# A change to a kernel

A Trainium2 kernel in raw Bass. Each change is traced through the code before it is run; then its result is given, and at the end why.

## The inputs

From the reference program:

~~~python
kernel_name = 'mk_adaln_ffn_d1_seqx_r4_ede8f9'
_drawn_inputs = setup_inputs
def setup_inputs(seed: int=0):
    np.random.seed(seed)
    _w = jnp.asarray
    def _rec_inputs():
        import jax
        import jax.numpy as jnp
        _rk = jax.random.key(seed)
        x = -0.000125 + 0.9999 * jax.random.normal(jax.random.fold_in(_rk, 1), (32, 256, 256), jnp.float32)
        _lenS = 256 - jax.random.randint(jax.random.fold_in(_rk, 7), (32,), 0, max(1, 256 // 4) + 1, jnp.int32)
        _lenS2 = 256 - jax.random.randint(jax.random.fold_in(_rk, 8), (32,), 0, max(1, 256 // 4) + 1, jnp.int32)
        cond_1024 = 0.00513981 + 1.0024 * jax.random.normal(jax.random.fold_in(_rk, 11), (32, 256), jnp.float32)
        return (x, cond_1024)
    x, cond_1024 = _rec_inputs()
    def _L0_cond_setup():
        import jax, jax.numpy as jnp
        import numpy as np
        IN_FEATURES = 256
        OUT_FEATURES = 256
        BATCH = 32
        SEQ = 256
        EPS = 1e-08
        key = jax.random.key(seed)
        k1, k2, k3 = jax.random.split(key, 3)
        Efou = jax.random.normal(k1, (BATCH, SEQ, IN_FEATURES), dtype=jnp.float32)
        y = jax.random.normal(k2, (BATCH, IN_FEATURES), dtype=jnp.float32)
        weight = jax.random.normal(k3, (IN_FEATURES, OUT_FEATURES), dtype=jnp.float32)
        return {'Efou': Efou, 'y': y, 'weight': weight}
    _L0_cond_all = _L0_cond_setup()
    _L0_cond_in = {k: v for k, v in _L0_cond_all.items() if k in ('weight',)}
    del _L0_cond_all
    def _L0_ffn_setup():
        import jax, jax.numpy as jnp
        import numpy as np
        B, S, D = (4, 512, 256)
        EXP = 4
        H = EXP * D
        E = 8
        TOP_K = 2
        key = jax.random.key(seed)
        ks = jax.random.split(key, 8)
        scale1 = 1.0 / np.sqrt(D)
        scale2 = 1.0 / np.sqrt(H)
        x = jax.random.normal(ks[0], (B, S, D), dtype=jnp.float32)
        W1 = jax.random.uniform(ks[1], (E, D, H), jnp.float32, -scale1, scale1)
        b1 = jax.random.uniform(ks[2], (E, H), jnp.float32, -scale1, scale1)
        W2 = jax.random.uniform(ks[3], (E, H, D), jnp.float32, -scale2, scale2)
        b2 = jax.random.uniform(ks[4], (E, D), jnp.float32, -scale2, scale2)
        Wr = jax.random.uniform(ks[5], (D, E), jnp.float32, -scale1, scale1)
        br = jax.random.uniform(ks[6], (E,), jnp.float32, -scale1, scale1)
        return {'input_emb': x, 'W1': W1, 'b1': b1, 'W2': W2, 'b2': b2, 'Wr': Wr, 'br': br}
    _L0_ffn_all = _L0_ffn_setup()
    _L0_ffn_in = {k: v for k, v in _L0_ffn_all.items() if k in ('W1', 'b1', 'W2', 'b2', 'Wr', 'br')}
    del _L0_ffn_all
    return {'x': x, 'cond_1024': cond_1024, 'L0_cond_weight': _L0_cond_in['weight'], 'L0_ffn_W1': _L0_ffn_in['W1'], 'L0_ffn_b1': _L0_ffn_in['b1'], 'L0_ffn_W2': _L0_ffn_in['W2'], 'L0_ffn_b2': _L0_ffn_in['b2'], 'L0_ffn_Wr': _L0_ffn_in['Wr'], 'L0_ffn_br': _L0_ffn_in['br']}
def setup_inputs(seed=0):
    import zlib
    import numpy as np
    out = dict(_drawn_inputs(seed))
    spreads = {}
    factors = {'L0_ffn_b1': 5.447, 'L0_ffn_b2': 4.419}
    for name, (base, spread) in spreads.items():
        noise = np.random.default_rng([zlib.crc32(name.encode()), seed]).standard_normal(out[name].shape)
        drawn = base * np.exp(spread * noise) if base else spread * noise
        out[name] = jnp.asarray(drawn.astype(out[name].dtype))
    for name, factor in factors.items():
        out[name] = (out[name] * factor).astype(out[name].dtype)
    return out
~~~

## The kernel

This version passes the check below. Parts that the changes do not touch are left out, as marked.

~~~python
import concourse.bass as bass
from concourse import mybir
from contextlib import ExitStack
def bass_adaln_moe_ffn(
    nc: bass.Bass,
    x: bass.AP,
    xT: bass.AP,
    condT: bass.AP,
    w: bass.AP,
    wT: bass.AP,
    wr: bass.AP,
    br: bass.AP,
    experts: bass.AP,
    b1: bass.AP,
    b2: bass.AP,
    slot_weight: bass.AP,
    out: bass.AP,
):
    f32 = mybir.dt.float32
    f32r = mybir.dt.float32r
    bf16 = mybir.dt.bfloat16
    i32 = mybir.dt.int32
    ALU = mybir.AluOpType
    ACT = mybir.ActivationFunctionType
    AX = mybir.AxisListType
    ds = bass.ds
    P = 128
    T, D = x.shape
    DC = D // P
    B = condT.shape[2]
    S = T // B
    ST = S // P
    NT = T // P
    E = br.shape[0]
    HC = b1.shape[2]
    NQ = experts.shape[1]
    CQ = HC // NQ
    QW = experts.shape[3]
    W1Q = DC * CQ * P
    TOPK = 2
    Q = (out.shape[0] - T) // P
    TB = Q * P
    MAXB = (TOPK * T + E * (TB - 1)) // TB
    NSC = MAXB * Q
    NJ = -(-T // TB)
    ZW = D + E
    EPS = 1e-8
    LAG = 2
    NHP = 2
    NHX = 4
    U = 8
    XG = 2
    NX = 4
    GT = U * ST
    NG = NT // GT
    NR = 21
    JW = 2 * E * 2
    TG = P // JW
    NTG = NT // TG
    HOT = 4
    INIT = 8
    z_rows = nc.dram_tensor("z_rows", (T + TB, ZW), f32, kind="Internal").ap()
    d_rows = nc.dram_tensor("d_rows", (B, ZW), f32, kind="Internal").ap()
    ctx = ExitStack()
    with ctx:
        def sb(name, shape, dt, stack=ctx):
            return stack.enter_context(nc.sbuf_tensor(name, shape, dt))
        def sem(name):
            return ctx.enter_context(nc.semaphore(name))
# ... lines 70 to 76 left out
        b2_all = sb("b2_all", [P, E, D], f32)
        ident = sb("ident", [P, P], f32)
        zero = sb("zero", [P, ZW], f32)
        raw = [sb(f"raw{k}", [P, QW], f32) for k in range(NQ)]
        cond_sb = sb("cond_sb", [P, DC, B], f32)
        ys = sb("ys", [P, DC, B], f32)
        ys2 = sb("ys2", [P, DC, B], f32)
        w_sb = sb("w_sb", [P, DC, D], f32)
        wT_sb = sb("wT_sb", [P, DC, D], f32)
        w2_sb = sb("w2_sb", [P, DC, D], f32)
        wr_sb = sb("wr_sb", [P, DC, E], f32)
        v = sb("v", [P, DC, B], f32)
        root = sb("root", [P, DC, B], f32)
        exp_tables = sb("exp_tables", [P, 1], f32)
        rough = sb("rough", [P, DC, B], f32)
        fix = sb("fix", [P, DC, B], f32)
        dT = sb("dT", [P, DC, B], f32)
        dwr = sb("dwr", [P, DC, B, E], f32)
        m_all = sb("m_all", [P, 2, DC, B * E], f32r)
        d_sb = sb("d_sb", [B, ZW], f32)
        br_rep = sb("br_rep", [P, E], f32)
        logit = sb("logit", [P, GT, E], f32)
        tie = sb("tie", [P, GT, E], f32)
        top = sb("top", [P, GT], f32)
        inv = sb("inv", [P, GT], f32)
        prob = sb("prob", [P, NT, E], f32)
        first = sb("first", [P, NT, E], f32)
        second = sb("second", [P, NT, E], f32)
        kept = sb("kept", [P, GT, E], f32)
        prefer = sb("prefer", [P, E], f32)
        chosen = sb("chosen", [P, E, NT], bf16)
        before = sb("before", [P, P], bf16)
# ... lines 109 to 131 left out
        z_all = sb("z_all", [P, NT, ZW], f32)
        stage_a = ExitStack()
        d_rep = sb("d_rep", [P, B, ZW], f32, stage_a)
        x_buf = sb("x_buf", [P, U // XG, DC, XG * S], f32, stage_a)
        x_s = [sb(f"x_s{u}", [P, DC, S], f32, stage_a) for u in range(2)]
        x_hi = [sb(f"x_hi{u}", [P, DC, S], f32r, stage_a) for u in range(NX)]
        x_lo = [sb(f"x_lo{u}", [P, DC, S], f32r, stage_a) for u in range(NX)]
        w_m = [sb(f"w_m{u}", [P, 2, DC, ZW], f32r, stage_a) for u in range(2)]
# ... lines 140 to 149 left out
        rank = sb("rank", [P, NT, E], f32, stage_r)
        mine = [sb(f"mine{k}", [P, NT, E], f32, stage_r) for k in range(TOPK)]
        hot = sb("hot", [P, TOPK, NT, 2, E, 2], bf16, stage_r)
# ... lines 153 to 168 left out
        psum = ctx.enter_context(nc.psum_tensor("psum", [P, 8, 512], f32))
        bank = [psum[:, i, :] for i in range(8)]
        d_ps, dr_ps = bank[0], bank[1]
        m_ps = [bank[2 + c] for c in range(DC)]
        z_ps = [psum[:, 4 + ST * u:4 + ST * (u + 1), 0:ZW] for u in range(2)]
        rank_ps, total_ps, table_ps, col_ps = bank[0], bank[1], bank[2], bank[3]
        BG = 512 // P
        part_ps = [bank[4 + i] for i in range(NTG // BG)]
# ... lines 177 to 190 left out
        s_drow = sem("s_drow")
        s_dst = sem("s_dst")
        s_drep = [sem(f"s_drep{g}") for g in range(NG)]
# ... lines 194 to 196 left out
        s_xhi = sem("s_xhi")
        s_xlo = sem("s_xlo")
        s_wm = sem("s_wm")
        s_zps = sem("s_zps")
        s_z = sem("s_z")
        s_route = sem("s_route")
        s_exp = sem("s_exp")
        s_chosen = sem("s_chosen")
        s_routed = sem("s_routed")
        s_zst = sem("s_zst")
        s_init = sem("s_init")
        s_rank = sem("s_rank")
        s_place = sem("s_place")
# ... lines 210 to 226 left out
        s_idxg = sem("s_idxg")
# ... lines 228 to 242 left out
        N_CONST = 17
        N_INPUTS = 4
        N_BIAS = 4
        N_BLOCKS = 4
        def blocks_of(eng):
            eng.wait_ge(s_blocks, N_BLOCKS)
            return eng.value_load(n_blocks[0:1, 0:1], min_val=2, max_val=MAXB)
        def last_of(eng):
            return eng.value_load(n_blocks[0:1, 1:2], min_val=1, max_val=MAXB - 1)
        def expert_of(eng, b):
            return eng.value_load(block_expert[0:1, ds(b, 1)], min_val=0, max_val=E - 1)
        block = ctx.enter_context(nc.Block())
        @block.sync
        def _(sp):
            sp.dma_start(cond_sb[:], condT).then_inc(s_in, 16)
            sp.dma_start(w_sb[:], w.rearrange("(c p) o -> p c o", p=P)).then_inc(s_in, 16)
            sp.dma_start(wT_sb[:], wT.rearrange("(c p) i -> p c i", p=P)).then_inc(s_in, 16)
            sp.dma_start(wr_sb[:], wr.rearrange("(c p) e -> p c e", p=P)).then_inc(s_in, 16)
            for g in range(U // XG):
                sp.dma_start(x_buf[:, g], xT[:, :, g * XG * S:(g + 1) * XG * S]).then_inc(s_x[g], 16)
            def copy_x(i):
                rows = T // INIT
                sp.dma_start(out[ds(i * rows, rows), :], x[ds(i * rows, rows), :]).then_inc(s_init, 16)
            def store_z(g):
                sp.wait_ge(s_routed, g + 1)
                sp.dma_start(z_rows[ds(g * GT * P, GT * P), :].rearrange("(n p) z -> p n z", p=P),
                             z_all[:, ds(g * GT, GT), :]).then_inc(s_zst, 16)
            def load_weights(e, k):
                sp.dma_start(raw[k][:], experts[e, k]).then_inc(s_raw[k], 16)
            def load_x(i):
                for g in range(U // XG):
                    sp.wait_ge(s_xs, ((i - 1) * U + (g + 1) * XG) * DC)
                    sp.dma_start(x_buf[:, g], xT[:, :, ds((i * U + g * XG) * S, XG * S)]).then_inc(s_x[g], 16)
            copy_x(0)
            sp.dma_start(br_rep[:], br.rearrange("(a e) -> a e", a=1).to_broadcast([P, E])).then_inc(s_bias, 16)
            sp.dma_start(weight_j[:], slot_weight).then_inc(s_bias, 16)
            sp.wait_ge(s_drow, 2)
            sp.dma_start(d_rows, d_sb[:]).then_inc(s_dst, 16)
            sp.wait_ge(s_dst, 16)
            def load_d(g):
                sp.dma_start(d_rep[:, g * U:(g + 1) * U, :].rearrange("p b z -> p (b z)"),
                             d_rows[g * U:(g + 1) * U, :].rearrange("(a b) z -> a (b z)", a=1)
                             .to_broadcast([P, U * ZW])).then_inc(s_drep[g], 16)
            for g in range(2):
                load_d(g)
# ... lines 288 to 318 left out
        def _(pool):
# ... lines 320 to 332 left out
            pool.affine_select(out=before[:], in_=before[:], compare_op=ALU.is_ge, fill=1.0, base=0,
                               pattern=[[-1, P]], channel_multiplier=1).then_inc(s_const, 1)
            pool.iota(prefer[:], pattern=[[-1, E]], base=E, channel_multiplier=0, **exact).then_inc(s_const, 1)
            pool.iota(steps[:], pattern=[[TB, NJ]], base=0, channel_multiplier=0, **exact).then_inc(s_const, 1)
            pool.iota(blocks[:], pattern=[[1, MAXB + 1]], base=0, channel_multiplier=0, **exact).then_inc(s_const, 1)
# ... lines 338 to 344 left out
                pool.dma_start(out[T + q * P:T + (q + 1) * P, :], zero[:, 0:D]).then_inc(s_put, 16)
            def x_lo_of(u, b):
                pool.wait_ge(s_xhi, b + 1)
                pool.tensor_tensor(out=x_lo[u % NX][:], in0=x_s[u % 2][:], in1=x_hi[u % NX][:].bitcast(f32),
                                   op=ALU.subtract).then_inc(s_xlo, 1)
            def router_columns(u, b, fresh):
                if not fresh:
                    pool.wait_ge(s_zps, b - 1)
                pool.tensor_copy(w_m[u % 2][:, :, :, D:ZW], m_all[:, :, :, ds(b * E, E)]).then_inc(s_wm, 1)
            pool.wait_ge(s_w, 6 * DC)
            for u in range(U):
# ... lines 356 to 362 left out
            for g in range(NTG):
                pool.tensor_scalar(col_hot[:, g, :], iota_col[:], col_j[:, g:g + 1], weight_j[:, g:g + 1],
                                   ALU.is_equal, ALU.mult).then_inc(s_colhot, 1)
            n = blocks_of(pool)
            pool.wait_ge(s_idx, 2)
            def gather(b, copied, count, constant):
                pool.tensor_copy(idx_get[:], idx_all[:, ds(b * Q, Q)]).then_inc(copied, 1)
                pool.wait_ge(*constant)
                pool.wait_ge(copied, count)
                for q in range(Q):
                    pool.indirect_dma_start(
                        out=z_row[:, q, :], out_offset=None, in_=z_rows,
                        in_offset=bass.IndirectOffsetOnAxis(ap=idx_get[:, q:q + 1], axis=0)).then_inc(s_get, 16)
            def row_free(b):
                pool.wait_ge(s_zt, b + 1)
                pool.wait_ge(s_rnext, b + 1)
            def scatter_add(b):
                pool.tensor_copy(idx_put[:], idx_all[:, ds(b * Q, Q)]).then_inc(s_idxp, 1)
                pool.wait_ge(s_init, INIT * 16)
                pool.wait_ge(s_idxp, b + 1)
                for q in range(Q):
                    pool.indirect_dma_start(
                        out=out, out_offset=bass.IndirectOffsetOnAxis(ap=idx_put[:, q:q + 1], axis=0),
                        in_=y[:, q, :], in_offset=None, compute_op=ALU.add).then_inc(s_put, 16)
            rows_stored = (s_zst, (NG + Q) * 16)
            gather(0, s_idxg0, 1, rows_stored)
            row_free(0)
            gather(1, s_idxg0, 2, rows_stored)
            with pool.Fori(1, n) as b:
                row_free(b)
                gather(b + 1, s_idxg, b, (s_routed, NG))
                pool.wait_ge(s_y, b * Q)
                pool.wait_ge(s_put, b * (16 * Q))
                scatter_add(b - 1)
# ... lines 397 to 404 left out
        def _(act):
            act.wait_ge(s_v, 1)
            act.activation(root[:], v[:], ACT.Sqrt).then_inc(s_root, 1)
            act.activation(exp_tables[:], v[:, 0, 0:1], ACT.Exp).then_inc(s_tables, 1)
            def x_hi_of(u, i, b):
                if u % XG == 0:
                    act.wait_ge(s_x[u // XG], (i + 1) * 16)
                for c in range(DC):
                    act.activation(x_s[u % 2][:, c, :], x_buf[:, u // XG, c, (u % XG) * S:(u % XG + 1) * S],
                                   ACT.Copy, scale=ys[:, c, ds(b, 1)]).then_inc(s_xs, 1)
                act.wait_ge(s_xs, (b + 1) * DC)
                act.activation(x_hi[u % NX][:], x_s[u % 2][:], ACT.Copy).then_inc(s_xhi, 1)
            def softmax_exp(g):
                act.wait_ge(s_route, g * NR + 3)
                act.activation(prob[:, ds(g * GT, GT), :], logit[:], ACT.Exp).then_inc(s_exp, 1)
            act.wait_ge(s_ys, 1)
            for u in range(U):
                if u >= NX:
                    act.wait_ge(s_zps, u - NX + 1)
                if u >= 2:
                    act.wait_ge(s_xlo, u - 1)
                x_hi_of(u, 0, u)
            with act.Fori(1, NG) as i:
                for u in range(U):
                    act.wait_ge(s_zps, i * U + u - NX + 1)
                    act.wait_ge(s_xlo, i * U + u - 1)
                    x_hi_of(u, i, i * U + u)
                    if u == 5:
                        softmax_exp(i - 1)
            softmax_exp(NG - 1)
            for k in range(TOPK):
                act.wait_ge(s_hot, 2 * (k + 1))
                act.activation(hot[:, k, :, 1], hot[:, k, :, 0], ACT.Copy, scale=row_no[:, 0:1]).then_inc(s_hot2, 1)
            act.wait_ge(s_colps, 1)
            act.activation(col_j[:], col_ps[:, 0:NTG], ACT.Copy).then_inc(s_colj, 1)
            for i in range(NTG // BG):
                act.wait_ge(s_part, (i + 1) * BG)
                act.activation(partial[:, i * 512:(i + 1) * 512], part_ps[i], ACT.Copy).then_inc(s_psb, 1)
            n = blocks_of(act)
            act.wait_ge(s_bias, N_BIAS * 16)
            def weights_hi(b, k, e, fresh):
                act.wait_ge(s_raw[k], e * 16 + 16)
                if not fresh:
                    act.wait_ge(s_h2, (b - 1) * HC + (k + 1) * CQ)
                act.activation(w_hi[k][:], raw[k][:], ACT.Copy).then_inc(s_whi, 1)
            def z_hi_of(b, fresh):
                act.wait_ge(s_zt, b + 1)
                if not fresh:
                    act.wait_ge(s_h1, b * HC)
                for c in range(DC):
                    act.activation(z_hi[:, c, :], zt_ps[c][:, 0:TB], ACT.Copy).then_inc(s_zhi, 1)
# ... lines 456 to 486 left out
        def _(dve):
            done = {}
            def step(ins, s):
                done[s.name] = done.get(s.name, 0) + 1
                ins.then_inc(s, 1)
                dve.wait_ge(s, done[s.name])
# ... lines 493 to 512 left out
            dve.tensor_tensor(out=dwr[:], in0=dT[:].unsqueeze(3).to_broadcast([P, DC, B, E]),
                              in1=wr_sb[:].unsqueeze(2).to_broadcast([P, DC, B, E]), op=ALU.mult).then_inc(s_d, 1)
            dve.wait_ge(s_dr, 1)
            dve.wait_ge(s_const, N_CONST)
            for c in range(DC):
                dve.tensor_copy(d_sb[:, c * P:(c + 1) * P], dr_ps[0:B, c * P:(c + 1) * P]).then_inc(s_drow, 1)
            dve.wait_ge(s_m, 1)
            for c in range(DC):
                dve.tensor_copy(m_all[:, 0, c, :], m_ps[c][:, 0:B * E]).then_inc(s_w, 1)
            dve.wait_ge(s_w, 5 * DC)
            for c in range(DC):
                dve.tensor_tensor(out=m_all[:, 1, c, :], in0=m_ps[c][:, 0:B * E],
                                  in1=m_all[:, 0, c, :].bitcast(f32), op=ALU.subtract).then_inc(s_w, 1)
            dve.wait_ge(s_w, 6 * DC)
            def z_of(u, b):
                dve.wait_ge(s_zps, b + 1)
                dve.tensor_tensor(out=z_all[:, ds(b * ST, ST), :], in0=z_ps[u % 2],
                                  in1=d_rep[:, ds(b, 1), :].to_broadcast([P, ST, ZW]), op=ALU.mult).then_inc(s_z, 1)
            def over_e(a):
                return a[:].unsqueeze(2).to_broadcast([P, GT, E])
            def route(u, g):
                tiles = ds(g * GT, GT)
                p_g, first_g, second_g = prob[:, tiles, :], first[:, tiles, :], second[:, tiles, :]
                prefer_g = prefer[:].unsqueeze(1).to_broadcast([P, GT, E])
                def step(n, ins):
                    ins.then_inc(s_route, 1)
                    dve.wait_ge(s_route, g * NR + n)
                if u == 0:
                    dve.wait_ge(s_z, (g + 1) * U)
                    step(1, dve.tensor_tensor(out=logit[:], in0=z_all[:, tiles, D:ZW],
                                              in1=br_rep[:].unsqueeze(1).to_broadcast([P, GT, E]), op=ALU.add))
                    step(2, dve.tensor_reduce(top[:], logit[:], AX.X, ALU.max))
                    step(3, dve.tensor_tensor(out=logit[:], in0=logit[:], in1=over_e(top), op=ALU.subtract))
                if u == 3:
                    dve.wait_ge(s_exp, g + 1)
                    step(4, dve.tensor_reduce(top[:], p_g, AX.X, ALU.add))
                    step(5, dve.reciprocal(inv[:], top[:]))
                    step(6, dve.tensor_tensor(out=p_g, in0=p_g, in1=over_e(inv), op=ALU.mult))
                if u == 4:
                    step(7, dve.tensor_reduce(top[:], p_g, AX.X, ALU.max))
                    step(8, dve.tensor_tensor(out=tie[:], in0=p_g, in1=over_e(top), op=ALU.is_equal))
                    step(9, dve.tensor_tensor(out=tie[:], in0=tie[:], in1=prefer_g, op=ALU.mult))
                    step(10, dve.tensor_reduce(top[:], tie[:], AX.X, ALU.max))
                if u == 5:
                    step(11, dve.tensor_tensor(out=first_g, in0=tie[:], in1=over_e(top), op=ALU.is_equal))
                    step(12, dve.scalar_tensor_tensor(out=logit[:], in0=first_g, scalar=-4.0, in1=p_g,
                                                      op0=ALU.mult, op1=ALU.add))
                    step(13, dve.tensor_reduce(top[:], logit[:], AX.X, ALU.max))
                    step(14, dve.tensor_tensor(out=tie[:], in0=logit[:], in1=over_e(top), op=ALU.is_equal))
                if u == 6:
                    step(15, dve.tensor_tensor(out=tie[:], in0=tie[:], in1=prefer_g, op=ALU.mult))
                    step(16, dve.tensor_reduce(top[:], tie[:], AX.X, ALU.max))
                    step(17, dve.tensor_tensor(out=second_g, in0=tie[:], in1=over_e(top), op=ALU.is_equal))
                    step(18, dve.tensor_tensor(out=tie[:], in0=first_g, in1=second_g, op=ALU.add))
                    dve.tensor_copy(chosen[:, :, tiles].rearrange("p e n -> p n e"), tie[:]).then_inc(s_chosen, 1)
                if u == 7:
                    step(19, dve.tensor_tensor(out=kept[:], in0=p_g, in1=tie[:], op=ALU.mult))
                    step(20, dve.tensor_reduce(top[:], kept[:], AX.X, ALU.add))
                    step(21, dve.reciprocal(inv[:], top[:]))
                    dve.tensor_tensor(out=z_all[:, tiles, D:ZW], in0=kept[:], in1=over_e(inv),
                                      op=ALU.mult).then_inc(s_routed, 1)
            dve.wait_ge(s_drep[0], 16)
            for u in range(U):
                z_of(u, u)
            dve.wait_ge(s_bias, 2 * 16)
            dve.wait_ge(s_drep[1], 16)
            for u in range(U):
                z_of(u, U + u)
                route(u, 0)
            for g in range(2, NG):
                dve.wait_ge(s_drep[g], 16)
            with dve.Fori(2, NG) as i:
                for u in range(U):
                    z_of(u, i * U + u)
                    route(u, i - 1)
            for u in range(U):
                route(u, NG - 1)
            def e_major(a):
                return a[:, 0:E * NT].rearrange("p (e n) -> p e n", e=E)
            def by_tile(a):
                return a[:, 0:E * NT].rearrange("p (e n) -> p n e", e=E)
            dve.wait_ge(s_zps, NT // ST)
            step(dve.memset(seen[:, 0:1], 0.0), s_place)
            dve.wait_ge(s_rank, 2)
# ... lines 597 to 602 left out
            dve.tensor_single_scalar(col_i[:], seen_i[:], P.bit_length() - 1,
                                     op=ALU.logical_shift_right).then_inc(s_place, 1)
            done[s_place.name] += 1
            step(dve.tensor_tensor(out=rank[:], in0=by_tile(rank_ps),
                                   in1=by_tile(rest_i), op=ALU.add), s_place)
            for k, best in enumerate((first, second)):
                step(dve.tensor_tensor(out=mine[k][:], in0=best[:], in1=rank[:], op=ALU.mult), s_place)
                step(dve.tensor_reduce(place[:, k, :], mine[k][:], AX.X, ALU.add), s_place)
            step(dve.tensor_scalar(over[:], place[:], float(P), None, ALU.is_ge), s_place)
            step(dve.scalar_tensor_tensor(out=row[:], in0=over[:], scalar=-float(P), in1=place[:],
                                          op0=ALU.mult, op1=ALU.add), s_place)
            for k, best in enumerate((first, second)):
                dve.tensor_tensor(out=hot[:, k, :, 0, :, 1], in0=best[:],
                                  in1=over[:, k, :].unsqueeze(2).to_broadcast([P, NT, E]), op=ALU.mult).then_inc(s_hot, 1)
                dve.wait_ge(s_hot, 2 * k + 1)
                dve.tensor_tensor(out=hot[:, k, :, 0, :, 0], in0=best[:], in1=hot[:, k, :, 0, :, 1],
                                  op=ALU.subtract).then_inc(s_hot, 1)
            step(dve.tensor_tensor(out=count_e[:], in0=seen[:, 1:E * NT + 1].rearrange("p (e n) -> p e n", e=E)[:, :, NT - 1],
                                   in1=start_e, op=ALU.subtract), s_place)
# ... lines 622 to 626 left out
            dve.tensor_copy(n_blocks[:, 0:1], nb_end[:, E - 1:E]).then_inc(s_blocks, 1)
            dve.tensor_scalar(n_blocks[:, 1:2], nb_end[:, E - 1:E], -1.0, None, ALU.add).then_inc(s_blocks, 1)
            step(dve.tensor_tensor(out=past[:], in0=blocks[:].unsqueeze(2).to_broadcast([P, MAXB + 1, E]),
                                   in1=nb_end[:].unsqueeze(1).to_broadcast([P, MAXB + 1, E]), op=ALU.is_ge), s_place)
            step(dve.tensor_reduce(ended[:], past[:], AX.X, ALU.add), s_place)
            dve.tensor_scalar(block_expert[:], ended[:], float(E - 1), None, ALU.min).then_inc(s_blocks, 1)
            for k in range(NQ):
                dve.memset(began[:, k:k + 1], 0.0).then_inc(s_wlo, 1)
# ... lines 635 to 655 left out
            def weights_lo(b, k):
                dve.wait_ge(s_whi, b * NQ + k + 1)
                dve.tensor_tensor(out=w_lo[k][:], in0=raw[k][:], in1=w_hi[k][:].bitcast(f32),
                                  op=ALU.subtract).then_inc(s_wlo, 1)
            def z_lo_of(b):
                for c in range(DC):
                    dve.wait_ge(s_zhi, b * DC + c + 1)
                    dve.tensor_tensor(out=z_lo[:, c, :], in0=zt_ps[c][:, 0:TB], in1=z_hi[:, c, :].bitcast(f32),
                                      op=ALU.subtract).then_inc(s_zlo, 1)
            def take_weights(b, fresh):
                e = expert_of(dve, b)
                dve.wait_ge(s_get, (b + 1) * (16 * Q))
                if not fresh:
                    dve.wait_ge(s_rcur, b)
                dve.tensor_copy(r_next[:], z_row[:, :, ds(e + D, 1)].rearrange("p q a -> p (q a)")).then_inc(s_rnext, 1)
            def y_of(b):
                dve.wait_ge(s_h2, (b + 1) * HC)
                dve.wait_ge(s_b2r, (b + 1) * Q)
                dve.wait_ge(s_put, (b + 1) * (16 * Q))
                for q in range(Q):
                    dve.scalar_tensor_tensor(out=y[:, q, :], in0=y_ps[q][:, 0:D], scalar=r_cur[:, q:q + 1],
                                             in1=b2_r[:, q, :], op0=ALU.mult, op1=ALU.add).then_inc(s_y, 1)
            def weights_of_block(b, fresh):
                dve.wait_ge(s_rnext, b + 1)
                if not fresh:
                    dve.wait_ge(s_y, b * Q)
                dve.tensor_copy(r_cur[:], r_next[:]).then_inc(s_rcur, 1)
# ... lines 683 to 714 left out
        def _(pe):
            pe.wait_ge(s_ys, 3)
            for oc in range(DC):
                for c in range(DC):
                    ins = pe.matmul(d_ps[:, oc * B:(oc + 1) * B], w2_sb[:, c, oc * P:(oc + 1) * P], ys2[:, c, :],
                                    start=(c == 0), stop=(c == DC - 1))
            ins.then_inc(s_sum, 1)
            pe.wait_ge(s_d, 5)
            pe.wait_ge(s_const, N_CONST)
            for c in range(DC):
                ins = pe.transpose(dr_ps[0:B, c * P:(c + 1) * P], dT[:, c, :], ident[:])
            ins.then_inc(s_dr, 1)
            pe.wait_ge(s_d, 6)
            for ic in range(DC):
                for c in range(DC):
                    ins = pe.matmul(m_ps[ic][:, 0:B * E], wT_sb[:, c, ic * P:(ic + 1) * P],
                                    dwr[:, c, :, :].rearrange("p b e -> p (b e)"), start=(c == 0), stop=(c == DC - 1))
            ins.then_inc(s_m, 1)
            def project(u, b):
                pe.wait_ge(s_xlo, b + 1)
                pe.wait_ge(s_wm, b + 1)
                for j in range(ST):
                    t = slice(j * P, (j + 1) * P)
                    for c in range(DC):
                        zp = z_ps[u % 2][:, j, :]
                        pe.matmul(zp, x_hi[u % NX][:, c, t], w_m[u % 2][:, 0, c, :], start=(c == 0), stop=False)
                        pe.matmul(zp, x_hi[u % NX][:, c, t], w_m[u % 2][:, 1, c, :], start=False, stop=False)
                        ins = pe.matmul(zp, x_lo[u % NX][:, c, t], w_m[u % 2][:, 0, c, :], start=False,
                                        stop=(c == DC - 1))
                ins.then_inc(s_zps, 1)
            pe.wait_ge(s_w, 6 * DC)
            for u in range(U):
                if u >= 2:
                    pe.wait_ge(s_z, u - 1)
                project(u, u)
            with pe.Fori(1, NG) as i:
                for u in range(U):
                    pe.wait_ge(s_z, i * U + u - 1)
                    project(u, i * U + u)
            pe.wait_ge(s_chosen, NG)
            chosen_all = chosen[:].rearrange("p e n -> p (e n)")
            pe.matmul(rank_ps[:, 0:NT * E], before[:], chosen_all, start=True, stop=True).then_inc(s_rank, 1)
            pe.matmul(total_ps[:, 0:NT * E], ones_bf[:], chosen_all, start=True, stop=True).then_inc(s_rank, 1)
            pe.wait_ge(s_colof, 4)
            for g in range(NTG):
                ins = pe.matmul(col_ps[:, g:g + 1],
                                col_of[:, g * TG:(g + 1) * TG].rearrange("p t s e o -> p (t s e o)"),
                                ident_bf[:, 0:1], start=True, stop=True)
            ins.then_inc(s_colps, 1)
            pe.wait_ge(s_hot2, TOPK)
            for g in range(NTG):
# ... lines 766 to 780 left out
            def transpose_z(b):
                pe.wait_ge(s_get, (b + 1) * (16 * Q))
                for c in range(DC):
                    for q in range(Q):
                        ins = pe.transpose(zt_ps[c][:, q * P:(q + 1) * P], z_row[:, q, c * P:(c + 1) * P], ident[:])
                ins.then_inc(s_zt, 1)
            def w1(part, c, dc):
                o = dc * CQ * P + (c % CQ) * P
                return part[c // CQ][:, o:o + P]
            def w2(part, c):
                o = W1Q + (c % CQ) * D
                return part[c // CQ][:, o:o + D]
# ... lines 793 to 805 left out
            def second_product(b, c, fresh):
                pe.wait_ge(s_hlo, b * HC + c + 1)
                if c == 0 and not fresh:
                    pe.wait_ge(s_y, b * Q)
                for q in range(Q):
                    hi = h_hi[c % NHX][:, q * P:(q + 1) * P]
                    lo = h_lo[c % NHX][:, q * P:(q + 1) * P]
                    yp = y_ps[q][:, 0:D]
                    pe.matmul(yp, hi, w2(w_hi, c), start=(c == 0), stop=False)
                    pe.matmul(yp, hi, w2(w_lo, c), start=False, stop=False)
                    ins = pe.matmul(yp, lo, w2(w_hi, c), start=False, stop=(c == HC - 1))
                ins.then_inc(s_h2, 1)
            def block_of_pe(b, fresh):
                for c in range(HC):
                    if c == HC - 1:
                        transpose_z(b + 1)
                    first_product(b, c, fresh)
                    if c >= LAG:
                        second_product(b, c - LAG, fresh)
                for c in range(HC - LAG, HC):
                    second_product(b, c, fresh)
# ... lines 827 to 830 left out
def kernel(**inputs):
# ... lines 832 to 835 left out
    P = 128
    Q = 3
    a = {k: _np.asarray(v) for k, v in inputs.items()}
    x = a["x"]
    B, S, D = x.shape
    w = a["L0_cond_weight"]
    W1, W2 = a["L0_ffn_W1"], a["L0_ffn_W2"]
    E, _, H = W1.shape
    HC, DC, NQ = H // P, D // P, 4
# ... lines 845 to 858 left out
    NT = B * S // P
    JW = 4 * E
# ... lines 861 to 865 left out
    args = [nc.dram_tensor(k, v.shape, _mybir.dt.from_np(v.dtype), kind="ExternalInput").ap()
            for k, v in arrays.items()]
    out = nc.dram_tensor("out", (B * S + Q * P, D), _mybir.dt.from_np(x.dtype), kind="ExternalOutput").ap()
# ... lines 869 to 872 left out
~~~

## The check

Each version is built for the chip and then run in the instruction-level simulator with its race detector on. The run must end, and the outputs must be finite and agree with the reference within bounds. A version can fail by a data race, a semaphore race, a deadlock, NaN or inf, wrong values, a read of memory that it has not written, or a refusal by the build. The simulator fills memory that was never written with NaN and refuses most reads of bytes that still belong to an earlier tile.

## Change 1, to the kernel above

~~~diff
--- before.py
+++ after.py
@@ -50,10 +50,12 @@
     NHX = 4
     U = 8
     XG = 2
+    NS = 4
     NX = 4
     GT = U * ST
     NG = NT // GT
-    NR = 21
+    N_BEST = 10
+    N_NEXT = 12
     JW = 2 * E * 2
     TG = P // JW
     NTG = NT // TG
@@ -77,13 +79,16 @@
         b2_all = sb("b2_all", [P, E, D], f32)
         ident = sb("ident", [P, P], f32)
         zero = sb("zero", [P, ZW], f32)
+        start = ExitStack()
+        w_sb = sb("w_sb", [P, DC, D], f32, start)
+        wT_sb = sb("wT_sb", [P, DC, D], f32, start)
+        w2_sb = sb("w2_sb", [P, DC, D], f32, start)
+        dwr = sb("dwr", [P, DC, B, E], f32, start)
+        start.close()
         raw = [sb(f"raw{k}", [P, QW], f32) for k in range(NQ)]
         cond_sb = sb("cond_sb", [P, DC, B], f32)
         ys = sb("ys", [P, DC, B], f32)
         ys2 = sb("ys2", [P, DC, B], f32)
-        w_sb = sb("w_sb", [P, DC, D], f32)
-        wT_sb = sb("wT_sb", [P, DC, D], f32)
-        w2_sb = sb("w2_sb", [P, DC, D], f32)
         wr_sb = sb("wr_sb", [P, DC, E], f32)
         v = sb("v", [P, DC, B], f32)
         root = sb("root", [P, DC, B], f32)
@@ -91,7 +96,6 @@
         rough = sb("rough", [P, DC, B], f32)
         fix = sb("fix", [P, DC, B], f32)
         dT = sb("dT", [P, DC, B], f32)
-        dwr = sb("dwr", [P, DC, B, E], f32)
         m_all = sb("m_all", [P, 2, DC, B * E], f32r)
         d_sb = sb("d_sb", [B, ZW], f32)
         br_rep = sb("br_rep", [P, E], f32)
@@ -99,6 +103,12 @@
         tie = sb("tie", [P, GT, E], f32)
         top = sb("top", [P, GT], f32)
         inv = sb("inv", [P, GT], f32)
+        best = sb("best", [P, GT], f32)
+        rest = sb("rest", [P, GT, E], f32)
+        tie2 = sb("tie2", [P, GT, E], f32)
+        top2 = sb("top2", [P, GT], f32)
+        inv2 = sb("inv2", [P, GT], f32)
+        both = sb("both", [P, GT, E], f32)
         prob = sb("prob", [P, NT, E], f32)
         first = sb("first", [P, NT, E], f32)
         second = sb("second", [P, NT, E], f32)
@@ -133,7 +143,7 @@
         stage_a = ExitStack()
         d_rep = sb("d_rep", [P, B, ZW], f32, stage_a)
         x_buf = sb("x_buf", [P, U // XG, DC, XG * S], f32, stage_a)
-        x_s = [sb(f"x_s{u}", [P, DC, S], f32, stage_a) for u in range(2)]
+        x_s = [sb(f"x_s{u}", [P, DC, S], f32, stage_a) for u in range(NS)]
         x_hi = [sb(f"x_hi{u}", [P, DC, S], f32r, stage_a) for u in range(NX)]
         x_lo = [sb(f"x_lo{u}", [P, DC, S], f32r, stage_a) for u in range(NX)]
         w_m = [sb(f"w_m{u}", [P, 2, DC, ZW], f32r, stage_a) for u in range(2)]
@@ -170,7 +180,8 @@
         bank = [psum[:, i, :] for i in range(8)]
         d_ps, dr_ps = bank[0], bank[1]
         m_ps = [bank[2 + c] for c in range(DC)]
-        z_ps = [psum[:, 4 + ST * u:4 + ST * (u + 1), 0:ZW] for u in range(2)]
+        NZ = 8 // ST
+        z_ps = [psum[:, (4 + ST * u) % 8:(4 + ST * u) % 8 + ST, 0:ZW] for u in range(NZ)]
         rank_ps, total_ps, table_ps, col_ps = bank[0], bank[1], bank[2], bank[3]
         BG = 512 // P
         part_ps = [bank[4 + i] for i in range(NTG // BG)]
@@ -199,10 +210,10 @@
         s_wm = sem("s_wm")
         s_zps = sem("s_zps")
         s_z = sem("s_z")
-        s_route = sem("s_route")
+        s_best = sem("s_best")
+        s_next = sem("s_next")
         s_exp = sem("s_exp")
         s_chosen = sem("s_chosen")
-        s_routed = sem("s_routed")
         s_zst = sem("s_zst")
         s_init = sem("s_init")
         s_rank = sem("s_rank")
@@ -264,7 +275,7 @@
                 rows = T // INIT
                 sp.dma_start(out[ds(i * rows, rows), :], x[ds(i * rows, rows), :]).then_inc(s_init, 16)
             def store_z(g):
-                sp.wait_ge(s_routed, g + 1)
+                sp.wait_ge(s_next, (g + 1) * N_NEXT)
                 sp.dma_start(z_rows[ds(g * GT * P, GT * P), :].rearrange("(n p) z -> p n z", p=P),
                              z_all[:, ds(g * GT, GT), :]).then_inc(s_zst, 16)
             def load_weights(e, k):
@@ -345,7 +356,7 @@
                 pool.dma_start(out[T + q * P:T + (q + 1) * P, :], zero[:, 0:D]).then_inc(s_put, 16)
             def x_lo_of(u, b):
                 pool.wait_ge(s_xhi, b + 1)
-                pool.tensor_tensor(out=x_lo[u % NX][:], in0=x_s[u % 2][:], in1=x_hi[u % NX][:].bitcast(f32),
+                pool.tensor_tensor(out=x_lo[u % NX][:], in0=x_s[u % NS][:], in1=x_hi[u % NX][:].bitcast(f32),
                                    op=ALU.subtract).then_inc(s_xlo, 1)
             def router_columns(u, b, fresh):
                 if not fresh:
@@ -390,7 +401,7 @@
             gather(1, s_idxg0, 2, rows_stored)
             with pool.Fori(1, n) as b:
                 row_free(b)
-                gather(b + 1, s_idxg, b, (s_routed, NG))
+                gather(b + 1, s_idxg, b, (s_next, NG * N_NEXT))
                 pool.wait_ge(s_y, b * Q)
                 pool.wait_ge(s_put, b * (16 * Q))
                 scatter_add(b - 1)
@@ -406,31 +417,37 @@
             act.wait_ge(s_v, 1)
             act.activation(root[:], v[:], ACT.Sqrt).then_inc(s_root, 1)
             act.activation(exp_tables[:], v[:, 0, 0:1], ACT.Exp).then_inc(s_tables, 1)
-            def x_hi_of(u, i, b):
+            def x_s_of(u, i, b):
                 if u % XG == 0:
                     act.wait_ge(s_x[u // XG], (i + 1) * 16)
                 for c in range(DC):
-                    act.activation(x_s[u % 2][:, c, :], x_buf[:, u // XG, c, (u % XG) * S:(u % XG + 1) * S],
+                    act.activation(x_s[u % NS][:, c, :], x_buf[:, u // XG, c, (u % XG) * S:(u % XG + 1) * S],
                                    ACT.Copy, scale=ys[:, c, ds(b, 1)]).then_inc(s_xs, 1)
+            def x_hi_of(u, b):
                 act.wait_ge(s_xs, (b + 1) * DC)
-                act.activation(x_hi[u % NX][:], x_s[u % 2][:], ACT.Copy).then_inc(s_xhi, 1)
+                act.activation(x_hi[u % NX][:], x_s[u % NS][:], ACT.Copy).then_inc(s_xhi, 1)
             def softmax_exp(g):
-                act.wait_ge(s_route, g * NR + 3)
+                act.wait_ge(s_best, g * N_BEST + 3)
                 act.activation(prob[:, ds(g * GT, GT), :], logit[:], ACT.Exp).then_inc(s_exp, 1)
             act.wait_ge(s_ys, 1)
             for u in range(U):
-                if u >= NX:
-                    act.wait_ge(s_zps, u - NX + 1)
-                if u >= 2:
-                    act.wait_ge(s_xlo, u - 1)
-                x_hi_of(u, 0, u)
+                if u >= NS:
+                    act.wait_ge(s_xlo, u - NS + 1)
+                x_s_of(u, 0, u)
+                if u > NX:
+                    act.wait_ge(s_zps, u - NX)
+                if u >= 1:
+                    x_hi_of(u - 1, u - 1)
             with act.Fori(1, NG) as i:
                 for u in range(U):
-                    act.wait_ge(s_zps, i * U + u - NX + 1)
-                    act.wait_ge(s_xlo, i * U + u - 1)
-                    x_hi_of(u, i, i * U + u)
-                    if u == 5:
+                    act.wait_ge(s_xlo, i * U + u - NS + 1)
+                    x_s_of(u, i, i * U + u)
+                    act.wait_ge(s_zps, i * U + u - NX)
+                    x_hi_of((u - 1) % U, i * U + u - 1)
+                    if u == 6:
                         softmax_exp(i - 1)
+            act.wait_ge(s_zps, NG * U - NX)
+            x_hi_of(U - 1, NG * U - 1)
             softmax_exp(NG - 1)
             for k in range(TOPK):
                 act.wait_ge(s_hot, 2 * (k + 1))
@@ -526,67 +543,97 @@
             dve.wait_ge(s_w, 6 * DC)
             def z_of(u, b):
                 dve.wait_ge(s_zps, b + 1)
-                dve.tensor_tensor(out=z_all[:, ds(b * ST, ST), :], in0=z_ps[u % 2],
+                dve.tensor_tensor(out=z_all[:, ds(b * ST, ST), :], in0=z_ps[u % NZ],
                                   in1=d_rep[:, ds(b, 1), :].to_broadcast([P, ST, ZW]), op=ALU.mult).then_inc(s_z, 1)
             def over_e(a):
                 return a[:].unsqueeze(2).to_broadcast([P, GT, E])
-            def route(u, g):
+            prefer_g = prefer[:].unsqueeze(1).to_broadcast([P, GT, E])
+            def best_step(n, g):
+                p_g = prob[:, ds(g * GT, GT), :]
+                if n == 1:
+                    dve.wait_ge(s_z, (g + 1) * U)
+                else:
+                    dve.wait_ge(s_best, g * N_BEST + n - 1)
+                if n == 1:
+                    ins = dve.tensor_tensor(out=logit[:], in0=z_all[:, ds(g * GT, GT), D:ZW],
+                                            in1=br_rep[:].unsqueeze(1).to_broadcast([P, GT, E]), op=ALU.add)
+                if n == 2:
+                    ins = dve.tensor_reduce(top[:], logit[:], AX.X, ALU.max)
+                if n == 3:
+                    ins = dve.tensor_tensor(out=logit[:], in0=logit[:], in1=over_e(top), op=ALU.subtract)
+                if n == 4:
+                    dve.wait_ge(s_exp, g + 1)
+                    ins = dve.tensor_reduce(top[:], p_g, AX.X, ALU.add)
+                if n == 5:
+                    ins = dve.reciprocal(inv[:], top[:])
+                if n == 6:
+                    ins = dve.tensor_tensor(out=p_g, in0=p_g, in1=over_e(inv), op=ALU.mult)
+                if n == 7:
+                    ins = dve.tensor_reduce(top[:], p_g, AX.X, ALU.max)
+                if n == 8:
+                    ins = dve.tensor_tensor(out=tie[:], in0=p_g, in1=over_e(top), op=ALU.is_equal)
+                if n == 9:
+                    ins = dve.tensor_tensor(out=tie[:], in0=tie[:], in1=prefer_g, op=ALU.mult)
+                if n == 10:
+                    ins = dve.tensor_reduce(best[:], tie[:], AX.X, ALU.max)
+                ins.then_inc(s_best, 1)
+            def next_step(n, g):
                 tiles = ds(g * GT, GT)
                 p_g, first_g, second_g = prob[:, tiles, :], first[:, tiles, :], second[:, tiles, :]
-                prefer_g = prefer[:].unsqueeze(1).to_broadcast([P, GT, E])
-                def step(n, ins):
-                    ins.then_inc(s_route, 1)
-                    dve.wait_ge(s_route, g * NR + n)
-                if u == 0:
-                    dve.wait_ge(s_z, (g + 1) * U)
-                    step(1, dve.tensor_tensor(out=logit[:], in0=z_all[:, tiles, D:ZW],
-                                              in1=br_rep[:].unsqueeze(1).to_broadcast([P, GT, E]), op=ALU.add))
-                    step(2, dve.tensor_reduce(top[:], logit[:], AX.X, ALU.max))
-                    step(3, dve.tensor_tensor(out=logit[:], in0=logit[:], in1=over_e(top), op=ALU.subtract))
-                if u == 3:
-                    dve.wait_ge(s_exp, g + 1)
-                    step(4, dve.tensor_reduce(top[:], p_g, AX.X, ALU.add))
-                    step(5, dve.reciprocal(inv[:], top[:]))
-                    step(6, dve.tensor_tensor(out=p_g, in0=p_g, in1=over_e(inv), op=ALU.mult))
-                if u == 4:
-                    step(7, dve.tensor_reduce(top[:], p_g, AX.X, ALU.max))
-                    step(8, dve.tensor_tensor(out=tie[:], in0=p_g, in1=over_e(top), op=ALU.is_equal))
-                    step(9, dve.tensor_tensor(out=tie[:], in0=tie[:], in1=prefer_g, op=ALU.mult))
-                    step(10, dve.tensor_reduce(top[:], tie[:], AX.X, ALU.max))
-                if u == 5:
-                    step(11, dve.tensor_tensor(out=first_g, in0=tie[:], in1=over_e(top), op=ALU.is_equal))
-                    step(12, dve.scalar_tensor_tensor(out=logit[:], in0=first_g, scalar=-4.0, in1=p_g,
-                                                      op0=ALU.mult, op1=ALU.add))
-                    step(13, dve.tensor_reduce(top[:], logit[:], AX.X, ALU.max))
-                    step(14, dve.tensor_tensor(out=tie[:], in0=logit[:], in1=over_e(top), op=ALU.is_equal))
-                if u == 6:
-                    step(15, dve.tensor_tensor(out=tie[:], in0=tie[:], in1=prefer_g, op=ALU.mult))
-                    step(16, dve.tensor_reduce(top[:], tie[:], AX.X, ALU.max))
-                    step(17, dve.tensor_tensor(out=second_g, in0=tie[:], in1=over_e(top), op=ALU.is_equal))
-                    step(18, dve.tensor_tensor(out=tie[:], in0=first_g, in1=second_g, op=ALU.add))
-                    dve.tensor_copy(chosen[:, :, tiles].rearrange("p e n -> p n e"), tie[:]).then_inc(s_chosen, 1)
-                if u == 7:
-                    step(19, dve.tensor_tensor(out=kept[:], in0=p_g, in1=tie[:], op=ALU.mult))
-                    step(20, dve.tensor_reduce(top[:], kept[:], AX.X, ALU.add))
-                    step(21, dve.reciprocal(inv[:], top[:]))
-                    dve.tensor_tensor(out=z_all[:, tiles, D:ZW], in0=kept[:], in1=over_e(inv),
-                                      op=ALU.mult).then_inc(s_routed, 1)
-            dve.wait_ge(s_drep[0], 16)
-            for u in range(U):
-                z_of(u, u)
+                if n == 1:
+                    dve.wait_ge(s_best, (g + 1) * N_BEST)
+                else:
+                    dve.wait_ge(s_next, g * N_NEXT + n - 1)
+                if n == 1:
+                    ins = dve.tensor_tensor(out=first_g, in0=tie[:], in1=over_e(best), op=ALU.is_equal)
+                if n == 2:
+                    ins = dve.scalar_tensor_tensor(out=rest[:], in0=first_g, scalar=-4.0, in1=p_g,
+                                                   op0=ALU.mult, op1=ALU.add)
+                if n == 3:
+                    ins = dve.tensor_reduce(top2[:], rest[:], AX.X, ALU.max)
+                if n == 4:
+                    ins = dve.tensor_tensor(out=tie2[:], in0=rest[:], in1=over_e(top2), op=ALU.is_equal)
+                if n == 5:
+                    ins = dve.tensor_tensor(out=tie2[:], in0=tie2[:], in1=prefer_g, op=ALU.mult)
+                if n == 6:
+                    ins = dve.tensor_reduce(top2[:], tie2[:], AX.X, ALU.max)
+                if n == 7:
+                    ins = dve.tensor_tensor(out=second_g, in0=tie2[:], in1=over_e(top2), op=ALU.is_equal)
+                if n == 8:
+                    ins = dve.tensor_tensor(out=both[:], in0=first_g, in1=second_g, op=ALU.add)
+                if n == 9:
+                    dve.tensor_copy(chosen[:, :, tiles].rearrange("p e n -> p n e"), both[:]).then_inc(s_chosen, 1)
+                    ins = dve.tensor_tensor(out=kept[:], in0=p_g, in1=both[:], op=ALU.mult)
+                if n == 10:
+                    ins = dve.tensor_reduce(top2[:], kept[:], AX.X, ALU.add)
+                if n == 11:
+                    ins = dve.reciprocal(inv2[:], top2[:])
+                if n == 12:
+                    ins = dve.tensor_tensor(out=z_all[:, tiles, D:ZW], in0=kept[:], in1=over_e(inv2), op=ALU.mult)
+                ins.then_inc(s_next, 1)
+            BEST = ((1, 2), (3,), (), (), (4, 5), (6, 7), (8, 9), (10,))
+            NEXT = ((1, 2), (3, 4), (5,), (6, 7), (8,), (9,), (10, 11), (12,))
+            def route(u, g_best, g_next):
+                for k in range(2):
+                    if g_next is not None and k < len(NEXT[u]):
+                        next_step(NEXT[u][k], g_next)
+                    if k < len(BEST[u]):
+                        best_step(BEST[u][k], g_best)
             dve.wait_ge(s_bias, 2 * 16)
             dve.wait_ge(s_drep[1], 16)
             for u in range(U):
                 z_of(u, U + u)
-                route(u, 0)
+                route(u, 0, None)
             for g in range(2, NG):
                 dve.wait_ge(s_drep[g], 16)
             with dve.Fori(2, NG) as i:
                 for u in range(U):
                     z_of(u, i * U + u)
-                    route(u, i - 1)
+                    route(u, i - 1, i - 2)
             for u in range(U):
-                route(u, NG - 1)
+                route(u, NG - 1, NG - 2)
+            for n in range(1, N_NEXT + 1):
+                next_step(n, NG - 1)
             def e_major(a):
                 return a[:, 0:E * NT].rearrange("p (e n) -> p e n", e=E)
             def by_tile(a):
@@ -605,17 +652,17 @@
             done[s_place.name] += 1
             step(dve.tensor_tensor(out=rank[:], in0=by_tile(rank_ps),
                                    in1=by_tile(rest_i), op=ALU.add), s_place)
-            for k, best in enumerate((first, second)):
-                step(dve.tensor_tensor(out=mine[k][:], in0=best[:], in1=rank[:], op=ALU.mult), s_place)
+            for k, is_mine in enumerate((first, second)):
+                step(dve.tensor_tensor(out=mine[k][:], in0=is_mine[:], in1=rank[:], op=ALU.mult), s_place)
                 step(dve.tensor_reduce(place[:, k, :], mine[k][:], AX.X, ALU.add), s_place)
             step(dve.tensor_scalar(over[:], place[:], float(P), None, ALU.is_ge), s_place)
             step(dve.scalar_tensor_tensor(out=row[:], in0=over[:], scalar=-float(P), in1=place[:],
                                           op0=ALU.mult, op1=ALU.add), s_place)
-            for k, best in enumerate((first, second)):
-                dve.tensor_tensor(out=hot[:, k, :, 0, :, 1], in0=best[:],
+            for k, is_mine in enumerate((first, second)):
+                dve.tensor_tensor(out=hot[:, k, :, 0, :, 1], in0=is_mine[:],
                                   in1=over[:, k, :].unsqueeze(2).to_broadcast([P, NT, E]), op=ALU.mult).then_inc(s_hot, 1)
                 dve.wait_ge(s_hot, 2 * k + 1)
-                dve.tensor_tensor(out=hot[:, k, :, 0, :, 0], in0=best[:], in1=hot[:, k, :, 0, :, 1],
+                dve.tensor_tensor(out=hot[:, k, :, 0, :, 0], in0=is_mine[:], in1=hot[:, k, :, 0, :, 1],
                                   op=ALU.subtract).then_inc(s_hot, 1)
             step(dve.tensor_tensor(out=count_e[:], in0=seen[:, 1:E * NT + 1].rearrange("p (e n) -> p e n", e=E)[:, :, NT - 1],
                                    in1=start_e, op=ALU.subtract), s_place)
@@ -736,7 +783,7 @@
                 for j in range(ST):
                     t = slice(j * P, (j + 1) * P)
                     for c in range(DC):
-                        zp = z_ps[u % 2][:, j, :]
+                        zp = z_ps[u % NZ][:, j, :]
                         pe.matmul(zp, x_hi[u % NX][:, c, t], w_m[u % 2][:, 0, c, :], start=(c == 0), stop=False)
                         pe.matmul(zp, x_hi[u % NX][:, c, t], w_m[u % 2][:, 1, c, :], start=False, stop=False)
                         ins = pe.matmul(zp, x_lo[u % NX][:, c, t], w_m[u % 2][:, 0, c, :], start=False,
@@ -744,12 +791,14 @@
                 ins.then_inc(s_zps, 1)
             pe.wait_ge(s_w, 6 * DC)
             for u in range(U):
-                if u >= 2:
-                    pe.wait_ge(s_z, u - 1)
+                if u == 1:
+                    pe.wait_ge(s_drow, 2)
+                if u >= NZ:
+                    pe.wait_ge(s_z, u - NZ + 1)
                 project(u, u)
             with pe.Fori(1, NG) as i:
                 for u in range(U):
-                    pe.wait_ge(s_z, i * U + u - 1)
+                    pe.wait_ge(s_z, i * U + u - NZ + 1)
                     project(u, i * U + u)
             pe.wait_ge(s_chosen, NG)
             chosen_all = chosen[:].rearrange("p e n -> p (e n)")
~~~

### Trace

1. The hunks, in the diff's order.
 - Constants: `NS = 4`, `N_BEST = 10`, `N_NEXT = 12` come in; `NR` goes.
 - SBUF: `w_sb`, `wT_sb`, `w2_sb`, `dwr` move to a `start` stack closed before `raw` is allocated. New tiles are `best`, `rest`, `tie2`, `top2`, `inv2`, `both`. `x_s` grows from 2 to 4 slots.
 - PSUM: `z_ps` grows from 2 to `NZ = 8 // ST` pairs of banks.
 - Semaphores: `s_route` and `s_routed` become `s_best` and `s_next`.
 - SP and Pool: `store_z` and `gather` wait on `s_next`; `x_lo_of` indexes `u % NS`.
 - ACT: scaling and high-part copies are split and skewed by one batch; `softmax_exp` moves to u == 6.
 - DVE: `route` becomes interleaved `best_step` and `next_step`; the head of the z sequence changes; `best` becomes `is_mine` in the placement code.
 - PE: waits use `NZ`, plus a new `s_drow` wait at u == 1.

2. Sizes. B = 32, S = 256, so T = 8192, ST = 2, NT = 64, GT = 16, NG = 4, NZ = 4. D = 256, DC = 2, E = 8, ZW = 264. HC = 8, NQ = 4, CQ = 2.

3. Early tiles under `raw`. w_sb, wT_sb and w2_sb take 2 * 256 * 4 = 2048 bytes each per partition, and dwr takes 2 * 32 * 8 * 4 = 2048, for 8192 together. Each raw tile holds 2 * 2 * 128 + 2 * 256 = 1024 floats, 4096 bytes, so the four early tiles lie under raw0 and raw1. Does a weight load land before the last matmul that reads wT_sb and dwr (the one that raises `s_m`)? The calls to `load_weights` fall in lines 288 to 318, which are left out. This stays a possible race, not an established one. The space freed is 8 KiB, while the new tiles and two x_s slots (4096 bytes) add less than that.

4. PSUM. `(4 + 2u) % 8` gives banks 4-5, 6-7, 0-1, 2-3 for u = 0, 1, 2, 3. Can project(2) overwrite bank 1 while DVE copies `dr_ps` out of it? PE waits `s_drow >= 2` at u == 1, and both copies increment that semaphore. Banks 2-3 hold m_ps; the last readers raise `s_w` to 6 * DC = 12, for which PE waits before its loop. The bank 0 data passes through dT before the transposes into bank 1, whose copies come later still on DVE. These accesses are ordered.

5. ACT slots. At u = 4, x_s[0] is rewritten after `s_xlo >= 1`, which says Pool finished batch 0; Pool itself waited for x_hi of batch 0. Then `s_zps >= 0` is not asked, because the condition is `u > NX`; x_hi_of(3, 3) writes slot 3, still fresh. At u = 5, `s_zps >= 1` covers x_hi[0], last read by project(0). In Fori with i = 1, u = 0, `s_zps >= 4` covers slot 3 for batch 7, last read by project(3). The tail waits `s_zps >= 28` for batch 31, slot 3, last used by batch 27. Slots hold up.

6. The z sequence on DVE. Removed are the lines
 `dve.wait_ge(s_drep[0], 16)`, `for u in range(U):`, `z_of(u, u)`.
 What now writes z for batches 0 to 7? After `BEST`, `NEXT` and `route` come `dve.wait_ge(s_bias, 2 * 16)`, `dve.wait_ge(s_drep[1], 16)`, then `z_of(u, U + u)`. With u = 0 that is z_of(0, 8). The Fori handles b = 16 to 31. No printed call passes b in 0..7, and no left-out lines lie between the definition of `z_of` and these loops.

7. Consequence for the semaphores, by hand. `z_of(0, 8)` starts with `dve.wait_ge(s_zps, 9)`, so DVE stops there until PE has completed nine projections. PE runs project(0) without a z wait, project(1) after `s_drow >= 2`, then project(2) and project(3), leaving `s_zps = 4`. At u = 4, `u >= NZ` holds, and PE waits `s_z >= 4 - 4 + 1 = 1`.
 The increment of `s_z` is in `z_of`, and its first call is the one blocked on `s_zps >= 9`. DVE needs 9 from PE, which has given 4; PE needs 1 from DVE, which has given 0.

8. Can another engine release either side? `s_zps` is incremented by `project` alone on PE, in order behind the blocked wait. The printed code of ACT, Pool and SP increments neither semaphore. The DVE code hidden before this point (lines 493 to 512) comes before `z_of` is defined. The Trainium skill names unsatisfiable semaphore waits among the usual causes of a kernel hang (Debugging Trainium Hangs), and this pair is one.

9. The other engines settle around it. ACT passes its first loop, since u = 7 needs only `s_zps >= 3`; in Fori i = 1, u = 0 needs 4, and u = 1 needs `s_zps >= 5` and stops. Pool's `router_columns` for a non-fresh b waits `s_zps >= b - 1`, so it stops as well. Nothing raises `s_zps` past 4.

10. Remaining places, briefly. Would the exp handshake hold otherwise? Step 4 of group g needs `s_exp >= g + 1` at u = 4; ACT reaches it at u = 6 with `s_xlo >= 8i + 3` and `s_zps >= 8i + 2`, both reachable without DVE moving on. The skewed steps keep separate tiles: `best` is written at best step 10 and read by next step 1 of the following round, and `tie` is rewritten only at best steps 8 and 9, after next step 1. Also, prob of group g-2 stays untouched, since groups differ. Step 9's `chosen` copy reads `both`, complete after step 8. In the placement code `best` no longer shadows the tile. `store_z` waits `(g + 1) * 12`, matching twelve increments per group.

11. Weighing. The certain fault is the missing first group of z on DVE: `s_zps >= 9` against `s_z >= 1`, closed on every schedule. The weight load over `wT_sb` or `dwr` is a possible race that depends on unprinted SP lines; were it unordered it could be reported earlier, since it would fall in the opening phase. A read of the unwritten tiles 0 to 15 of z_all never gets its turn, because the run does not get that far. The forecast is a deadlock.

Verdict before the run: it deadlocks (chance of passing: 2 in 100).

### Result

The version deadlocked.

~~~text
DeadlockException: Deadlock detected!
simulate(): machine quiescent with 16 timeline(s) still parked — deadlock:
  core 0 I-1337: parked on SemWait { wait: SyncWait { sync_type: semaphore, id: 126, ant_name: Some("s_zps"), wait_mode: sem_ge_imm, wait_value: Some(9), wait_reg: None }, receive_overhead_ns: 7 }
  core 0 I-2167: parked on SemWait { wait: SyncWait { sync_type: semaphore, id: 127, ant_name: Some("s_z"), wait_mode: sem_ge_imm, wait_value: Some(1), wait_reg: None }, receive_overhead_ns: 12 }
  core 0 I-2940: parked on SemWait { wait: SyncWait { sync_type: semaphore, id: 122, ant_name: Some("s_xs"), wait_mode: sem_ge_reg, wait_value: None, wait_reg: Some("SP_tmp_101") }, receive_overhead_ns: 0 }
  core 0 I-438: parked on SemWait { wait: SyncWait { sync_type: semaphore, id: 126, ant_name: Some("s_zps"), wait_mode: sem_ge_imm, wait_value: Some(5), wait_reg: None }, receive_overhead_ns: 35 }
[cut]
~~~

## Trying a fix

Steps 6 and 7 found this fault. The message shows it: I-1337 waits for `s_zps` 9, the first `z_of(0, 8)` on DVE, and I-2167 for `s_z` 1, PE at u == 4. A repair must restore `z_of` for batches 0 to 7, behind `s_drep[0]`.

~~~diff
--- before.py
+++ after.py
@@ -620,4 +620,7 @@
                     if k < len(BEST[u]):
                         best_step(BEST[u][k], g_best)
+            dve.wait_ge(s_drep[0], 16)
+            for u in range(U):
+                z_of(u, u)
             dve.wait_ge(s_bias, 2 * 16)
             dve.wait_ge(s_drep[1], 16)
~~~

`z_of(0, 0)` asks only `s_zps >= 1` and raises `s_z` to 1, which frees PE at u == 4. The count of `s_z` then reaches 32 in batch order, and z slot u % 4 matches on both engines. Two risks rest on left-out SP lines: `store_z` may stand before a needed `load_x`, since routing now ends a round later, and weight loads may overtake readers of the early tiles under `raw`. Both weigh little. Chance of passing: 88 in 100.

The patched version passed the check.

The run confirms that the restored calls end the circular wait and that no second fault hid behind it in the check; the patched version was not run on a chip. The patch cures the fault with the order the kernel had before and takes back only the change's removal of those calls and of their wait. The two risks in the forecast were guesses at left-out SP lines. The run met neither, but it does not show how those lines are ordered.

## Why change 1 failed

The rule comes from the code's own counts: a consumer's first wait may not exceed what its producer can deliver before it waits for an increment that this consumer gives only behind that first wait. Before the change, the `z_of(u, u)` loop kept these lines safe, since each call asked only for the next projection. A chip would hang too, since the Trainium skill's page Debugging Trainium Hangs names unsatisfiable semaphore waits as a cause.

The trace in hindsight. The forecast of a deadlock was right, and steps 6 and 7 decided it. Step 9's stop of Pool fits the message: the immediate 5 is the value of `pool.wait_ge(s_zps, b - 1)` at b = 6, while ACT's wait for 5 stands inside a `Fori` and depends on i.

Step 10's "prob of group g-2" fits only if g is the loop index; counted from the group of the best steps, `route(u, i - 1, i - 2)` pairs it with g-1. The groups differ either way.

Step 3's possible race of `raw` loads over `wT_sb` and `dwr` rested on left-out SP lines. The patched version keeps that layout and passed with the race detector on, so the doubt did not come true in the check. Step 4's path of bank 0 data through `dT` also rests on unprinted DVE lines, and the same run reported no race there.

To carry over. When a pipeline's prologue is rewritten, list the batch numbers each consumer call receives and compare its first producer wait with how far the producer can run on its buffer slots before it waits for that consumer.
